# A change to a kernel

A Trainium2 kernel in raw Bass. Each change is traced through the code before it is run; then its result is given, and at the end why.

## The inputs

From the reference program:

~~~python
kernel_name = 'mk_conv_attn_hybrid_d2_conv_nchw512_r4_565495'
~~~

The reference program's inputs, by name, type and shape:

~~~text
x: float32 [8, 128, 16, 16]
L0_conv_wq: float32 [64, 128]
L0_conv_bq: float32 [64]
L0_conv_wk: float32 [64, 128]
L0_conv_bk: float32 [64]
L0_conv_wv: float32 [128, 128]
L0_conv_wkm: float32 [1, 128]
L0_conv_bkm: float32 [1]
L0_conv_gamma: float32 [1]
L1_attn_q_w: float32 [128, 128]
L1_attn_q_b: float32 [128]
L1_attn_k_w: float32 [128, 128]
L1_attn_k_b: float32 [128]
L1_attn_v_w: float32 [128, 128]
L1_attn_v_b: float32 [128]
L1_attn_out_w: float32 [128, 128]
L1_attn_out_b: float32 [128]
L1_ffn_router_w: float32 [128, 8]
L1_ffn_w1: float32 [8, 128, 256]
L1_ffn_w2: float32 [8, 256, 128]
L1_ffn_w3: float32 [8, 128, 256]
~~~

## The kernel

This version passes the check below. Parts that the changes do not touch are left out, as marked.

~~~python
from contextlib import ExitStack
import numpy as np
import concourse.bass as bass
from concourse import mybir
ALU = mybir.AluOpType
ACT = mybir.ActivationFunctionType
AX = mybir.AxisListType
F32 = mybir.dt.float32
BF16 = mybir.dt.bfloat16
I32 = mybir.dt.int32
U32 = mybir.dt.uint32
P = 128
B = 8
N = 256
T = N // P
NT = B * T
TOKENS = B * N
PROJ = 64
H = 8
D = P // H
E = 8
F = 256
FK = F // P
TOP_K = 2
LN_EPS = 1e-5
DEN_EPS = 1e-6
CAP = TOKENS + P
DUMMY = E * CAP
BLOCKS = TOP_K * TOKENS // P + E - 1
ROW = P + 2
W_COL, DEST_COL = P, P + 1
SKIP = 1 << 20
READ = 8
RING = 12
PARTS = 6
(BANK_CQK, BANK_CV, BANK_SIM, BANK_PT, BANK_CO, BANK_XT, BANK_QK, BANK_V, BANK_AT, BANK_Y, BANK_X2T, BANK_LOG,
 BANK_RANK) = 0, 2, 1, 0, 2, 3, 4, 5, 3, 5, 7, 7, 7
BANK_SC = 6
WARM_MATMULS = 16
VECTOR_SHARE = 3
STEPS = B + 12
C_ID = 0
C_COS = C_ID + P
C_EXPERT = C_COS + B * H
C_ECAP = C_EXPERT + E
C_HALF = C_ECAP + E
C_TURN = C_HALF + T
C_TURN_ROW = C_TURN + 1
C_END = C_TURN_ROW + 1
V_QB, V_KB, V_CQB, V_CKB, V_GAMMA, V_END = range(6)
T_ROW, T_EXPERT = range(2)
def constants():
# ... lines 53 to 62 left out
    before = np.triu(np.ones((P, P), np.float32), 1)
    both = np.concatenate([before, np.ones((P, P), np.float32)], axis=1)
    dest = (np.arange(TOP_K)[None, None, :] * TOKENS + np.arange(P)[:, None, None] * NT
            + np.arange(NT)[None, :, None])
    return f, both, dest.reshape(P, NT * TOP_K).astype(np.int32)
def hybrid_block(nc, x_ch, x_tok, w_conv, w_lin, w_router, w13, w2, vecs, bias_rows, cst_f, cst_tri, cst_dest,
                 out):
    ctx = ExitStack()
    with ctx:
        def sb(name, shape, dt=F32):
            return ctx.enter_context(nc.sbuf_tensor(name, shape, dt))
        def sem(name):
            return ctx.enter_context(nc.semaphore(name))
        rows_x = nc.dram_tensor("rows_x", [E * CAP + P, ROW], F32, kind="Internal").ap()
        rows_y = nc.dram_tensor("rows_y", [TOP_K * TOKENS, P], F32, kind="Internal").ap()
        X = sb("X", [P, B, N])
        XT = sb("XT", [P, B, T, P])
        WC = sb("WC", [P, 2 * (PROJ + 1) + P])
        WL = sb("WL", [P, 4 * P])
        WR = sb("WR", [P, E])
        W13 = sb("W13", [P, E * 2 * F])
        W2 = sb("W2", [P, E * FK * P])
        VEC = sb("VEC", [P, V_END])
        BR = sb("BR", [65, 2 * P])
        CF = sb("CF", [P, C_END])
        TRI32 = sb("TRI32", [P, 2 * P])
        TRI = sb("TRI", [P, 2 * P], BF16)
        DEST = sb("DEST", [P, NT * TOP_K], I32)
        wq, wk, wv = WC[:, 0:PROJ + 1], WC[:, PROJ + 1:2 * PROJ + 2], WC[:, 2 * PROJ + 2:]
        lq, lk, lv, lo = (WL[:, n * P:(n + 1) * P] for n in range(4))
        ident = CF[:, C_ID:C_ID + P]
        b_part = [sb(f"b_part{n}", [65, 2 * P], BF16) for n in range(3)]
        b_rest = [sb(f"b_rest{n}", [65, 2 * P]) for n in range(2)]
        BIAS = sb("BIAS", [65, 2 * P], BF16)
        ONES = sb("ONES", [65, P], BF16)
# ... lines 98 to 112 left out
        ve1 = sb("ve1", [P, 2, T])
        rs1 = sb("rs1", [P, 2, T])
        xn = sb("xn", [P, 2, T, P])
        xnT = sb("xnT", [P, 2, N])
        qT = sb("qT", [P, 2, N])
        kT = sb("kT", [P, B, N])
        vt = sb("vt", [P, B, T * P])
        qk = sb("qk", [P, 2, B, N])
        den = sb("den", [P, 2, T * H])
        denm = sb("denm", [P, 2, T * H])
        dinv = sb("dinv", [P, 2, T * H])
        sco = sb("sco", [P, 2, B, T * H])
        num = sb("num", [P, 2, B, T * P])
        attT = sb("attT", [P, 2, N])
        t2 = sb("t2", [P, NT, P])
        st2 = sb("st2", [P, 2, T, 6])
        mv2 = sb("mv2", [P, 2, T, 2])
        ve2 = sb("ve2", [P, 2, T])
        rs2 = sb("rs2", [P, 2, T])
# ... lines 132 to 165 left out
        WB = sb("WB", [P, 2, 2 * F])
# ... lines 167 to 169 left out
        ps = ctx.enter_context(nc.psum_tensor("ps", [P, 8, 512], F32))
# ... lines 171 to 178 left out
        ps_v = bank(BANK_V)[:, 0:T * P].rearrange("p (t c) -> p t c", t=T)
        ps_sc = bank(BANK_SC)[:, 0:B * T * H].rearrange("p (j g) -> p j g", j=B)
        ps_aT = bank(BANK_AT)[:, 0:N]
        ps_y = bank(BANK_Y)[:, 0:T * P].rearrange("p (t c) -> p t c", t=T)
        ps_x2T = bank(BANK_X2T)[:, 0:N]
# ... lines 184 to 217 left out
        rs1_done = sem("rs1_done")
        xn_done = sem("xn_done")
        xT_done = sem("xT_done")
        xT_read = sem("xT_read")
        lqk_done = sem("lqk_done")
        lqk_read = sem("lqk_read")
        lv_done = sem("lv_done")
        lv_read = sem("lv_read")
        qk_done = sem("qk_done")
        qkv_done = sem("qkv_done")
        sc_done = sem("sc_done")
        sco_done = sem("sco_done")
        num_done = sem("num_done")
        aT_done = sem("aT_done")
        aT_read = sem("aT_read")
        y_done = sem("y_done")
        t2_done = sem("t2_done")
        gsc_done = sem("gsc_done")
        ve2_done = sem("ve2_done")
# ... lines 237 to 247 left out
        scattered = sem("scattered")
        cnt_done = sem("cnt_done")
        pad_row_done = sem("pad_row_done")
        steer_done = sem("steer_done")
        table_turned = sem("table_turned")
        table_done = sem("table_done")
        pads_stored = sem("pads_stored")
        rinv_done = sem("rinv_done")
        den_done = sem("den_done")
        denm_done = sem("denm_done")
        dinv_done = sem("dinv_done")
        eg1_done = sem("eg1_done")
        wfirst_done = sem("wfirst_done")
        mask_done = sem("mask_done")
        base_done = sem("base_done")
        where_done = sem("where_done")
        st1_done = sem("st1_done")
        mv1_done = sem("mv1_done")
        st2_done = sem("st2_done")
# ... lines 267 to 277 left out
        yb_done_pe = sem("yb_done_pe")
        yb_done = sem("yb_done")
        yb_stored = [sem(f"yb_stored{n}") for n in range(RING)]
        y1_loaded = [sem(f"y1_loaded{n}") for n in range(PARTS)]
        y2_loaded = [sem(f"y2_loaded{n}") for n in range(PARTS)]
        sum_done = sem("sum_done")
        out_stored = sem("out_stored")
        block = ctx.enter_context(nc.Block())
        rows_y_v = rows_y.rearrange("(c p t) d -> c p t d", c=TOP_K, p=P)
        def on_vector(i):
            return (i + 1) // VECTOR_SHARE
        def vector_shares(n):
            return sum(on_vector(i) > 0 for i in range(n))
        def nums(n):
            return sum(1 + i.bit_length() for i in range(n))
        def run_step(step, *stages):
            for stage, lag, *which in stages:
                if 0 <= step - lag < B:
                    stage(step - lag, *which)
        def pad_lists(eng, experts):
            eng.wait_ge(pad_row_done, 1)
            held = [eng.alloc_register(f"pad_row{e}") for e in experts]
            eng.reg_load(held, pad_row[0:1, experts[0]:experts[-1] + 1])
            for reg in held:
                row = eng.snap(reg, min_val=0, max_val=DUMMY - P)
                eng.dma_start(rows_x[bass.ds(row, P), :], pad[:, :]).then_inc(pads_stored, 16)
        def table_reader(eng, line, most):
            sets = [[eng.alloc_register(f"line{line}_{half}_{n}") for n in range(READ)] for half in range(2)]
            def read(s):
                held = sets[s // READ % 2]
                if s % READ == 0:
                    m = min(READ, BLOCKS - s)
                    eng.reg_load(held[0:m], table[line:line + 1, s:s + m])
                return eng.snap(held[s % READ], min_val=0, max_val=most)
            return read
        @block.sync
        def _(sp):
# ... lines 315 to 356 left out
        def _(pool):
            pool.memset(pad[:, 0:DEST_COL], 0.0).then_inc(pad_ready, 1)
            pool.memset(pad[:, DEST_COL:ROW].bitcast(I32), SKIP).then_inc(pad_ready, 1)
            pool.wait_ge(ld_dest, 16)
            pool.tensor_copy(xrow[:, :, :, DEST_COL].bitcast(I32).rearrange("p t c -> p (t c)"),
                             DEST[:, :]).then_inc(dest_ready, 1)
            def rstd_lin(i):
                pool.wait_ge(ve1_done, i + 1)
                if i >= 2:
                    pool.wait_ge(xn_done, 2 * (i - 1))
                pool.tensor_tensor(rs1[:, i % 2, :], ve1[:, i % 2, :], CF[:, C_HALF:C_HALF + T], ALU.pow).then_inc(rs1_done, 1)
            def rstd_ffn(i):
                pool.wait_ge(ve2_done, i + 1)
                if i >= 2:
                    pool.wait_ge(xrow_done, 2 * (i - 1))
                pool.tensor_tensor(rs2[:, i % 2, :], ve2[:, i % 2, :], CF[:, C_HALF:C_HALF + T], ALU.pow).then_inc(rs2_done, 1)
            def products(i):
                pool.wait_ge(lqk_read, 2 * (i + 1))
                if i >= 2:
                    pool.wait_ge(sc_done, i - 1)
                a = on_vector(i)
                pool.tensor_tensor(qk[:, i % 2, a:i + 1, :], kT[:, a:i + 1, :],
                                   qT[:, i % 2, :].unsqueeze(1).broadcast_to([P, i + 1 - a, N]), ALU.mult).then_inc(qk_done, 1)
            def scatter(i, t):
                pool.wait_ge(slot_done, i + 1)
                pool.wait_ge(w_done, 2 * (i + 1))
                pool.wait_ge(xrow_done, 2 * (i + 1))
                pool.wait_ge(dest_ready, 1)
                for c in range(TOP_K):
                    g = (i * T + t) * TOP_K + c
                    pool.indirect_dma_start(rows_x, bass.IndirectOffsetOnAxis(ap=slot[:, g:g + 1], axis=0),
                                            xrow[:, i * T + t, c, :], None, bounds_check=DUMMY + P - 1,
                                            oob_is_err=False).then_inc(scattered, 16)
            for step in range(STEPS):
                run_step(step, (scatter, 9, 0), (scatter, 9, 1), (rstd_lin, 2), (rstd_ffn, 6), (products, 3))
            last_row = pool.to_reg(TOP_K * TOKENS - 1)
            for s in range(BLOCKS):
                n = s % RING
                pool.wait_ge(yb_done, s + 1)
                pool.indirect_dma_start(
                    rows_y, bass.IndirectOffsetOnAxis(ap=xb[:, n, DEST_COL:ROW].bitcast(I32), axis=0),
                    yb[:, n, :], None, bounds_check=last_row, oob_is_err=False).then_inc(yb_stored[n], 16)
        @block.scalar
        def _(act):
            act.wait_ge(ld_vec, 16)
            act.mul(cqb8[:, :], VEC[0:PROJ + 1, V_CQB:V_CQB + 1], PROJ ** -0.5).then_inc(cqb_ready, 1)
            def conv_qk(i):
                b = i % 2
                act.wait_ge(cqk_done, i + 1)
                if i == 0:
                    act.wait_ge(cqb_ready, 1)
                if i >= 2:
                    act.wait_ge(sim_done, i - 1)
                act.activation(cq[:, b, :], ps_cqk[0:PROJ + 1, 0, :], ACT.Identity, bias=cqb8[:, :],
                               scale=PROJ ** -0.5).then_inc(cqk_read, 1)
                act.activation(ck[:, b, :], ps_cqk[0:PROJ + 1, 1, :], ACT.Identity,
                               bias=VEC[0:PROJ + 1, V_CKB:V_CKB + 1]).then_inc(cqk_read, 1)
            def conv_v(i):
                act.wait_ge(cv_done, i + 1)
                if i >= 2:
                    act.wait_ge(co_done, i - 1)
                act.activation(cv[:, i % 2, :, :], ps_cv, ACT.Copy).then_inc(cv_read, 1)
            def conv_exp(i):
                b = i % 2
                act.wait_ge(max_done, i + 1)
                if i >= 2:
                    act.wait_ge(pT_done, i - 1)
                    act.wait_ge(gsc_done, i - 1)
                for t in range(T):
                    act.activation(prob[:, b, t, :], ps_sim[:, t, :], ACT.Exp, bias=nmax[:, b, t:t + 1],
                                   accum_out=rsum[:, b, t:t + 1]).then_inc(exp_done, 1)
            def conv_pT(i):
                act.wait_ge(pT_done, i + 1)
                if i >= 2:
                    act.wait_ge(co_done, i - 1)
                act.activation(probT[:, i % 2, :, :], ps_pT, ACT.Copy).then_inc(pT_read, 1)
            def lin_xT(i):
                act.wait_ge(xT_done, i + 1)
                if i >= 2:
                    act.wait_ge(lv_done, i - 1)
                act.activation(xnT[:, i % 2, :], ps_xT, ACT.Copy).then_inc(xT_read, 1)
            def lin_qk(i):
                act.wait_ge(lqk_done, i + 1)
                if i >= 2:
                    act.wait_ge(qk_done, i - 1)
                if vector_shares(max(i - 1, 0)) > 0:
                    act.wait_ge(qkv_done, vector_shares(i - 1))
                act.activation(qT[:, i % 2, :], ps_qk[:, 0, :], ACT.Relu, bias=VEC[:, V_QB:V_QB + 1]).then_inc(lqk_read, 1)
                act.activation(kT[:, i, :], ps_qk[:, 1, :], ACT.Relu, bias=VEC[:, V_KB:V_KB + 1]).then_inc(lqk_read, 1)
            def lin_v(i):
                act.wait_ge(lv_done, i + 1)
                act.activation(vt[:, i, :].rearrange("p (t c) -> p t c", t=T), ps_v, ACT.Copy).then_inc(lv_read, 1)
            def lin_aT(i):
                act.wait_ge(aT_done, i + 1)
                if i >= 2:
                    act.wait_ge(y_done, i - 1)
                act.activation(attT[:, i % 2, :], ps_aT, ACT.Copy).then_inc(aT_read, 1)
            def route_xT(i):
                act.wait_ge(x2T_done, i + 1)
                if i >= 2:
                    act.wait_ge(log_done, i - 1)
                act.activation(x2T[:, i % 2, :], ps_x2T, ACT.Copy).then_inc(x2T_read, 1)
            def route_exp(i):
                act.wait_ge(gap_done, i + 1)
                if i >= 2:
                    act.wait_ge(w_done, 2 * (i - 1))
                act.activation(eg[:, i % 2, :], gap[:, i % 2, :], ACT.Exp).then_inc(eg_done, 1)
            for step in range(STEPS):
                run_step(step, (route_xT, 8), (conv_qk, 1), (lin_qk, 4), (conv_v, 1), (lin_v, 5), (lin_aT, 6), (conv_pT, 2),
                         (lin_xT, 3), (route_exp, 8), (conv_exp, 1))
            act.activation(warm[:, :], cqb8[:, :], ACT.Silu)
            act.wait_ge(pad_ready, 2)
            pad_lists(act, range(E // 2, E))
            def turned_x(s):
                act.wait_ge(xbT_done, s + 1)
                if s >= 3:
                    act.wait_ge(gu_done, s - 2)
                act.activation(xbT[:, s % 3, :], ps_xbT, ACT.Copy).then_inc(xbT_read, 1)
            def silu(s):
                act.wait_ge(gu_done, s + 1)
                if s >= 2:
                    act.wait_ge(hid_done, s - 1)
                act.activation(gate[:, s % 2, :], ps_gu[s % 2][:, 0:F], ACT.Silu).then_inc(gate_done, 1)
# ... lines 480 to 485 left out
        def _(pe):
            bank_users = {}
            def bank_free(bank_number, read, count):
                if bank_number in bank_users:
                    pe.wait_ge(*bank_users[bank_number])
                bank_users[bank_number] = (read, count)
            def conv_proj_qk(i):
                if i == 0:
                    pe.wait_ge(ld_conv, 16)
                pe.wait_ge(ld_x[i], 32)
                bank_free(BANK_CQK, cqk_read, 2 * (i + 1))
                pe.matmul(ps_cqk[0:PROJ + 1, 0, :], wq, X[:, i, :], start=True, stop=True)
                pe.matmul(ps_cqk[0:PROJ + 1, 1, :], wk, X[:, i, :], start=True, stop=True).then_inc(cqk_done, 1)
            def conv_proj_v(i):
                pe.wait_ge(ld_x[i], 32)
                bank_free(BANK_CV, cv_read, i + 1)
                for t in range(T):
                    last = pe.matmul(ps_cv[:, t, :], X[:, i, t * P:(t + 1) * P], wv, start=True, stop=True)
                last.then_inc(cv_done, 1)
            def conv_scores(i):
                b = i % 2
                pe.wait_ge(cqk_read, 2 * (i + 1))
                bank_free(BANK_SIM, exp_done, 2 * (i + 1))
                for t in range(T):
                    last = pe.matmul(ps_sim[:, t, :], cq[:, b, t * P:(t + 1) * P], ck[:, b, :], start=True, stop=True)
                last.then_inc(sim_done, 1)
            def conv_turn(i):
                if i == 0:
                    pe.wait_ge(ld_cst, 16)
                pe.wait_ge(exp_done, 2 * (i + 1))
                bank_free(BANK_PT, pT_read, i + 1)
                for k in range(T):
                    for t in range(T):
                        last = pe.transpose(ps_pT[:, k, t * P:(t + 1) * P], prob[:, i % 2, t, k * P:(k + 1) * P], ident)
                last.then_inc(pT_done, 1)
            def conv_out(i):
                b = i % 2
                pe.wait_ge(pT_read, i + 1)
                pe.wait_ge(cv_read, i + 1)
                bank_free(BANK_CO, t1_done, 2 * (i + 1))
                for t in range(T):
                    for k in range(T):
                        last = pe.matmul(ps_co[:, t, :], probT[:, b, k, t * P:(t + 1) * P], cv[:, b, k, :],
                                         start=(k == 0), stop=(k == T - 1))
                last.then_inc(co_done, 1)
            def lin_turn(i):
                pe.wait_ge(xn_done, 2 * (i + 1))
                bank_free(BANK_XT, xT_read, i + 1)
                for t in range(T):
                    last = pe.transpose(ps_xT[:, t * P:(t + 1) * P], xn[:, i % 2, t, :], ident)
                last.then_inc(xT_done, 1)
            def lin_proj_qk(i):
                if i == 0:
                    pe.wait_ge(ld_lin, 32)
                    pe.wait_ge(bias_ready, 1)
                pe.wait_ge(xT_read, i + 1)
                bank_free(BANK_QK, lqk_read, 2 * (i + 1))
                pe.matmul(ps_qk[:, 0, :], lq, xnT[:, i % 2, :], start=True, stop=True)
                pe.matmul(ps_qk[:, 1, :], lk, xnT[:, i % 2, :], start=True, stop=True).then_inc(lqk_done, 1)
            def lin_proj_v(i):
                pe.wait_ge(xT_read, i + 1)
                bank_free(BANK_V, lv_read, i + 1)
                for t in range(T):
                    pe.matmul(ps_v[:, t, :], xnT[:, i % 2, t * P:(t + 1) * P], lv, start=True, stop=False)
                    last = pe.matmul(ps_v[:, t, :], ONES[:, :], vb_row, start=False, stop=True)
                last.then_inc(lv_done, 1)
            def lin_scores(i, share):
                first, end = ((0, on_vector(i)), (on_vector(i), i + 1))[share]
                if first == end:
                    return
                if share == 0:
                    pe.wait_ge(qkv_done, vector_shares(i + 1))
                else:
                    pe.wait_ge(qk_done, i + 1)
                if i >= 1:
                    pe.wait_ge(sco_done, i)
                for j in range(first, end):
                    heads = CF[:, C_COS + (i - j) * H:C_COS + (i - j + 1) * H]
                    for t in range(T):
                        last = pe.matmul(ps_sc[:, j, t * H:(t + 1) * H], qk[:, i % 2, j, t * P:(t + 1) * P], heads,
                                         start=True, stop=True)
                if share == 1:
                    last.then_inc(sc_done, 1)
            def lin_out_turn(i):
                pe.wait_ge(num_done, nums(i + 1))
                bank_free(BANK_AT, aT_read, i + 1)
                for t in range(T):
                    last = pe.transpose(ps_aT[:, t * P:(t + 1) * P], num[:, i % 2, 0, t * P:(t + 1) * P], ident)
                last.then_inc(aT_done, 1)
            def lin_out(i):
                pe.wait_ge(aT_read, i + 1)
                bank_free(BANK_Y, t2_done, i + 1)
                for t in range(T):
                    pe.matmul(ps_y[:, t, :], attT[:, i % 2, t * P:(t + 1) * P], lo, start=True, stop=False)
                    last = pe.matmul(ps_y[:, t, :], ONES[:, :], ob_row, start=False, stop=True)
                last.then_inc(y_done, 1)
            def route_turn(i):
                pe.wait_ge(xrow_done, 2 * (i + 1))
                bank_free(BANK_X2T, x2T_read, i + 1)
                for t in range(T):
                    last = pe.transpose(ps_x2T[:, t * P:(t + 1) * P], xrow[:, i * T + t, 0, 0:P], ident)
                last.then_inc(x2T_done, 1)
            def route_logits(i):
                pe.wait_ge(x2T_read, i + 1)
                bank_free(BANK_LOG, topi_done, 2 * (i + 1))
                for t in range(T):
                    last = pe.matmul(ps_log[:, t, :], x2T[:, i % 2, t * P:(t + 1) * P], WR[:, :], start=True, stop=True)
                last.then_inc(log_done, 1)
            def route_rank(i):
                pe.wait_ge(hits_done, 3 * (i + 1))
                bank_free(BANK_RANK, base_done, i + 1)
                pe.wait_ge(tri_ready, 1)
                for t in range(T):
                    pe.matmul(ps_rank[:, t, :], TRI[:, 0:P], hits[:, i % 2, t, :], start=True, stop=False)
                    last = pe.matmul(ps_rank[:, t, :], TRI[:, P:2 * P], seen[:, i * T + t, :], start=False, stop=True)
                last.then_inc(rank_done, 1)
            for step in range(STEPS):
                run_step(step, (lin_proj_qk, 4), (lin_proj_v, 5), (route_rank, 9), (conv_proj_v, 1), (lin_out_turn, 6),
                         (conv_turn, 2), (conv_scores, 1), (route_logits, 8), (lin_out, 6), (lin_turn, 3), (conv_out, 2),
                         (lin_scores, 4, 0), (conv_proj_qk, 0), (lin_scores, 4, 1), (route_turn, 7))
            pe.wait_ge(slot_done, B)
            pe.matmul(ps_cnt, TRI[:, P:2 * P], seen[:, NT, :], start=True, stop=True).then_inc(cnt_done, 1)
            pe.wait_ge(steer_done, 2)
            pe.transpose(ps_table, steer[:, :], CF[0:BLOCKS, C_ID:C_ID + BLOCKS]).then_inc(table_turned, 1)
            def turn_x(s):
                if s >= 1:
                    pe.wait_ge(xbT_read, s)
                pe.wait_ge(xb_loaded[s % RING], 16 * (s // RING + 1))
                pe.transpose(ps_xbT, xb[:, s % RING, 0:P], ident).then_inc(xbT_done, 1)
            def gate_up(s, e):
                if s >= 2:
                    pe.wait_ge(hid_done, s - 1)
                pe.wait_ge(xbT_read, s + 1)
                pe.wait_ge(wb_done, s + 1)
                for k in range(2 * FK):
                    last = pe.matmul(ps_gu[s % 2][:, k * P:(k + 1) * P], WB[:, s % 2, k * P:(k + 1) * P], xbT[:, s % 3, :],
                                     start=True, stop=True)
                last.then_inc(gu_done, 1)
            def down(s, e):
                if s >= 1:
                    pe.wait_ge(yb_done, s)
                pe.wait_ge(hid_done, s + 1)
                for k in range(FK):
                    last = pe.matmul(ps_yb, hid[:, s % 3, k * P:(k + 1) * P], W2[:, bass.ds(e * (FK * P) + k * P, P)],
                                     start=(k == 0), stop=(k == FK - 1))
                last.then_inc(yb_done_pe, 1)
# ... lines 632 to 648 left out
        def _(dv):
            links = [0]
            def link(ins):
                links[0] += 1
                ins.then_inc(dve, 1)
                dv.wait_ge(dve, links[0])
# ... lines 655 to 672 left out
            dv.wait_ge(ld_cst, 16)
            def conv_max(i):
                dv.wait_ge(sim_done, i + 1)
                if i >= 2:
                    dv.wait_ge(exp_done, 2 * (i - 1))
                dv.tensor_reduce(nmax[:, i % 2, :], ps_sim, AX.X, ALU.max, negate=True).then_inc(max_done, 1)
            def conv_inverse(i):
                dv.wait_ge(exp_done, 2 * (i + 1))
                dv.reciprocal(rinv[:, i % 2, :], rsum[:, i % 2, :]).then_inc(rinv_done, 1)
            def conv_scale(i):
                dv.wait_ge(rinv_done, i + 1)
                dv.tensor_scalar(gsc[:, i % 2, :], rinv[:, i % 2, :], VEC[:, V_GAMMA:V_GAMMA + 1], None, ALU.mult)\
                  .then_inc(gsc_done, 1)
            def conv_add(i):
                dv.wait_ge(co_done, i + 1)
                dv.wait_ge(ld_x[i], 32)
                dv.wait_ge(gsc_done, i + 1)
                for t in range(T):
                    dv.scalar_tensor_tensor(out=t1[:, i, t, :], in0=ps_co[:, t, :], scalar=gsc[:, i % 2, t:t + 1],
                                            in1=XT[:, i, t, :], op0=ALU.mult, op1=ALU.add).then_inc(t1_done, 1)
            def lin_stats(i):
                dv.wait_ge(t1_done, 2 * (i + 1))
                for t in range(T):
                    dv.bn_stats(st1[:, i % 2, t, :], t1[:, i, t, :]).then_inc(st1_done, 1)
            def lin_moments(i):
                dv.wait_ge(st1_done, 2 * (i + 1))
                if i >= 2:
                    dv.wait_ge(xn_done, 2 * (i - 1))
                for t in range(T):
                    dv.bn_aggr(mv1[:, i % 2, t, :], st1[:, i % 2, t, :]).then_inc(mv1_done, 1)
            def lin_eps(i):
                dv.wait_ge(mv1_done, 2 * (i + 1))
                if i >= 2:
                    dv.wait_ge(rs1_done, i - 1)
                dv.tensor_scalar(ve1[:, i % 2, :], mv1[:, i % 2, :, 1], LN_EPS, None, ALU.add).then_inc(ve1_done, 1)
            def lin_norm(i):
                dv.wait_ge(rs1_done, i + 1)
                if i >= 2:
                    dv.wait_ge(xT_done, i - 1)
                for t in range(T):
                    dv.tensor_scalar(xn[:, i % 2, t, :], t1[:, i, t, :], mv1[:, i % 2, t, 0:1],
                                     rs1[:, i % 2, t:t + 1], ALU.subtract, ALU.mult).then_inc(xn_done, 1)
            def lin_products(i):
                a = on_vector(i)
                if a > 0:
                    dv.wait_ge(lqk_read, 2 * (i + 1))
                    dv.wait_ge(sc_done, i - 1)
                    dv.tensor_tensor(qk[:, i % 2, 0:a, :], kT[:, 0:a, :],
                                     qT[:, i % 2, :].unsqueeze(1).broadcast_to([P, a, N]), ALU.mult)\
                      .then_inc(qkv_done, 1)
            def lin_sum(i):
                dv.wait_ge(sc_done, i + 1)
                dv.tensor_reduce(den[:, i % 2, :], ps_sc[:, 0:i + 1, :].rearrange("p j g -> p g j"), AX.X, ALU.add)\
                  .then_inc(den_done, 1)
            def lin_floor(i):
                dv.wait_ge(den_done, i + 1)
                dv.tensor_scalar(denm[:, i % 2, :], den[:, i % 2, :], DEN_EPS, None, ALU.max).then_inc(denm_done, 1)
            def lin_inverse(i):
                dv.wait_ge(denm_done, i + 1)
                dv.reciprocal(dinv[:, i % 2, :], denm[:, i % 2, :]).then_inc(dinv_done, 1)
            def lin_weights(i):
                dv.wait_ge(dinv_done, i + 1)
                if i >= 2:
                    dv.wait_ge(num_done, nums(i - 1))
                dv.tensor_tensor(sco[:, i % 2, 0:i + 1, :], ps_sc[:, 0:i + 1, :],
                                 dinv[:, i % 2, :].unsqueeze(1).broadcast_to([P, i + 1, T * H]),
                                 ALU.mult).then_inc(sco_done, 1)
            def lin_values(i):
                dv.wait_ge(sco_done, i + 1)
                dv.wait_ge(lv_read, i + 1)
                if i >= 2:
                    dv.wait_ge(aT_done, i - 1)
                m, b = i + 1, i % 2
                w = sco[:, b, 0:m, :].rearrange("p j g -> p (j g)").unsqueeze(2).broadcast_to([P, m * T * H, D])
                dv.tensor_tensor(num[:, b, 0:m, :].rearrange("p j (g d) -> p (j g) d", d=D),
                                 vt[:, 0:m, :].rearrange("p j (g d) -> p (j g) d", d=D), w, ALU.mult)\
                  .then_inc(num_done, 1)
            def lin_fold(i, level):
                m = i + 1
                for _ in range(level):
                    m -= m // 2
                half = m // 2
                if half > 0:
                    b = i % 2
                    dv.wait_ge(num_done, nums(i) + 1 + level)
                    dv.tensor_tensor(num[:, b, 0:half, :], num[:, b, 0:half, :], num[:, b, m - half:m, :], ALU.add)\
                      .then_inc(num_done, 1)
            def lin_add(i):
                dv.wait_ge(y_done, i + 1)
                dv.tensor_tensor(t2[:, i * T:(i + 1) * T, :], ps_y, t1[:, i, :, :], ALU.add).then_inc(t2_done, 1)
            def route_stats(i):
                dv.wait_ge(t2_done, i + 1)
                for t in range(T):
                    dv.bn_stats(st2[:, i % 2, t, :], t2[:, i * T + t, :]).then_inc(st2_done, 1)
            def route_moments(i):
                dv.wait_ge(st2_done, 2 * (i + 1))
                if i >= 2:
                    dv.wait_ge(xrow_done, 2 * (i - 1))
                for t in range(T):
                    dv.bn_aggr(mv2[:, i % 2, t, :], st2[:, i % 2, t, :]).then_inc(mv2_done, 1)
            def route_eps(i):
                dv.wait_ge(mv2_done, 2 * (i + 1))
                if i >= 2:
                    dv.wait_ge(rs2_done, i - 1)
                dv.tensor_scalar(ve2[:, i % 2, :], mv2[:, i % 2, :, 1], LN_EPS, None, ALU.add).then_inc(ve2_done, 1)
            def route_norm(i):
                dv.wait_ge(rs2_done, i + 1)
                for t in range(T):
                    dv.tensor_scalar(xrow[:, i * T + t, :, 0:P],
                                     t2[:, i * T + t, :].unsqueeze(1).broadcast_to([P, TOP_K, P]),
                                     mv2[:, i % 2, t, 0:1], rs2[:, i % 2, t:t + 1], ALU.subtract, ALU.mult)\
                      .then_inc(xrow_done, 1)
            def route_top(i):
                dv.wait_ge(log_done, i + 1)
                for t in range(T):
                    dv.max(top[:, i % 2, t, :], ps_log[:, t, :]).then_inc(top_done, 1)
            def route_index(i):
                dv.wait_ge(top_done, 2 * (i + 1))
                for t in range(T):
                    dv.max_index(topi[:, i % 2, t, :], top[:, i % 2, t, :], ps_log[:, t, :]).then_inc(topi_done, 1)
                if i >= 2:
                    dv.wait_ge(eg_done, i - 1)
                dv.tensor_tensor(gap[:, i % 2, :], top[:, i % 2, :, 1], top[:, i % 2, :, 0], ALU.subtract)\
                  .then_inc(gap_done, 1)
            def route_mask(i):
                dv.wait_ge(topi_done, 2 * (i + 1))
                shape = [P, T, TOP_K, E]
                dv.tensor_tensor(mask[:, i % 2, :, :].rearrange("p (t c) e -> p t c e", c=TOP_K),
                                 CF[:, C_EXPERT:C_EXPERT + E].unsqueeze(1).unsqueeze(1).broadcast_to(shape),
                                 topi[:, i % 2, :, 0:TOP_K].unsqueeze(3).broadcast_to(shape), ALU.is_equal)\
                  .then_inc(mask_done, 1)
            def route_hits(i):
                dv.wait_ge(mask_done, i + 1)
                if i >= 2:
                    dv.wait_ge(rank_done, i - 1)
                m = mask[:, i % 2, :, :].rearrange("p (t c) e -> p t c e", c=TOP_K)
                dv.tensor_tensor(hits[:, i % 2, :, :], m[:, :, 0, :], m[:, :, 1, :], ALU.add).then_inc(hits_done, 1)
            def route_seen(i, t):
                dv.wait_ge(hits_done, 3 * i + 1 + t)
                n = i * T + t
                dv.tensor_tensor(seen[:, n + 1, :], seen[:, n, :], hits[:, i % 2, t, :], ALU.add)\
                  .then_inc(hits_done, 1)
            def route_sum(i):
                dv.wait_ge(eg_done, i + 1)
                dv.tensor_scalar(eg1[:, i % 2, :], eg[:, i % 2, :], 1.0, None, ALU.add).then_inc(eg1_done, 1)
            def route_first(i):
                dv.wait_ge(eg1_done, i + 1)
                dv.reciprocal(wfirst[:, i % 2, :], eg1[:, i % 2, :]).then_inc(wfirst_done, 1)
            def route_weights(i):
                dv.wait_ge(wfirst_done, i + 1)
                tiles = xrow[:, i * T:(i + 1) * T, :, :]
                dv.tensor_copy(tiles[:, :, 0, W_COL], wfirst[:, i % 2, :]).then_inc(w_done, 1)
                dv.tensor_tensor(tiles[:, :, 1, W_COL], eg[:, i % 2, :], wfirst[:, i % 2, :], ALU.mult).then_inc(w_done, 1)
            def route_base(i):
                dv.wait_ge(rank_done, i + 1)
                dv.tensor_tensor(base[:, i % 2, :, :], ps_rank,
                                 CF[:, C_ECAP:C_ECAP + E].unsqueeze(1).broadcast_to([P, T, E]), ALU.add)\
                  .then_inc(base_done, 1)
            def route_where(i):
                dv.wait_ge(base_done, i + 1)
                dv.tensor_tensor(where[:, i % 2, :, :].rearrange("p (t c) e -> p t c e", c=TOP_K),
                                 mask[:, i % 2, :, :].rearrange("p (t c) e -> p t c e", c=TOP_K),
                                 base[:, i % 2, :, :].unsqueeze(2).broadcast_to([P, T, TOP_K, E]), ALU.mult)\
                  .then_inc(where_done, 1)
            def route_slots(i):
                dv.wait_ge(where_done, i + 1)
                g = T * TOP_K
                with nc.allow_low_precision(reason="whole numbers below 2 ** 24, summed in float32"):
                    dv.tensor_reduce(slot[:, i * g:(i + 1) * g], where[:, i % 2, :, :], AX.X, ALU.add)\
                      .then_inc(slot_done, 1)
            for step in range(STEPS):
                run_step(step, (route_mask, 12), (lin_add, 10), (route_hits, 12), (conv_add, 6), (lin_fold, 9, 1), (lin_stats, 6),
                         (conv_inverse, 5), (route_stats, 10), (route_sum, 12), (route_seen, 12, 0), (lin_moments, 6),
                         (conv_scale, 5), (route_moments, 10), (route_seen, 12, 1), (lin_eps, 6), (route_first, 12),
                         (lin_fold, 9, 2), (lin_sum, 8), (route_eps, 10), (lin_floor, 8), (route_weights, 12),
                         (lin_inverse, 8), (lin_norm, 6), (lin_weights, 8), (route_base, 12), (lin_products, 7),
                         (route_where, 12), (lin_values, 8), (conv_max, 4), (route_slots, 12), (route_top, 11),
                         (route_norm, 10), (route_index, 11), (lin_fold, 8, 0))
            dv.wait_ge(cnt_done, 1)
            link(dv.tensor_copy(cnt[:, :], ps_cnt))
            dv.tensor_tensor(pad_row[:, :], cnt[0:1, :], CF[0:1, C_ECAP:C_ECAP + E], ALU.add).then_inc(pad_row_done, 1)
            link(dv.tensor_scalar(up[:, :], cnt[:, :], float(P - 1), None, ALU.add))
            link(dv.tensor_scalar(nbi[:, :], up[:, :], P.bit_length() - 1, None, ALU.logical_shift_right))
            link(dv.tensor_copy(nblk[:, :], nbi[:, :]))
            link(dv.tensor_tensor_scan(ends[:, :], one8[:, :], nblk[:, :], 0.0, ALU.mult, ALU.add))
            link(dv.tensor_scalar(past[:, :], ends[0:BLOCKS, :], CF[0:BLOCKS, C_TURN:C_TURN + 1], None, ALU.is_le))
            link(dv.tensor_tensor(skipped[:, :], past[:, :], nblk[0:BLOCKS, :], ALU.mult))
            link(dv.tensor_reduce(exp_f[:, :], past[:, :], AX.X, ALU.add))
            link(dv.tensor_reduce(first_f[:, :], skipped[:, :], AX.X, ALU.add))
            link(dv.tensor_scalar(rel_f[:, :], first_f[:, :], -float(P), CF[0:BLOCKS, C_TURN_ROW:C_TURN_ROW + 1],
                                  ALU.mult, ALU.add))
            link(dv.scalar_tensor_tensor(out=row_f[:, :], in0=exp_f[:, :], scalar=float(CAP), in1=rel_f[:, :],
                                         op0=ALU.mult, op1=ALU.add))
            dv.tensor_scalar(steer[:, T_ROW:T_ROW + 1], row_f[:, :], float(DUMMY), None, ALU.min).then_inc(steer_done, 1)
            dv.tensor_scalar(steer[:, T_EXPERT:T_EXPERT + 1], exp_f[:, :], float(E - 1), None, ALU.min)\
              .then_inc(steer_done, 1)
            dv.wait_ge(table_turned, 1)
            dv.tensor_copy(table[:, :], ps_table).then_inc(table_done, 1)
            def hidden(s):
                dv.wait_ge(gate_done, s + 1)
                if s >= 3:
                    dv.wait_ge(yb_done_pe, s - 2)
                dv.tensor_tensor(hid[:, s % 3, :], gate[:, s % 2, :], ps_gu[s % 2][:, F:2 * F], ALU.mult)\
                  .then_inc(hid_done, 1)
            def weights(s):
                if s >= 2:
                    dv.wait_ge(gu_done, s - 1)
                dv.tensor_copy(WB[:, s % 2, :], W13[:, bass.ds(experts[s] * (2 * F), 2 * F)]).then_inc(wb_done, 1)
                if s + 1 < BLOCKS:
                    experts.append(expert(s + 1))
            def weigh(s):
                n = s % RING
                dv.wait_ge(yb_done_pe, s + 1)
                if s >= RING:
                    dv.wait_ge(yb_stored[n], 16 * (s // RING))
                dv.tensor_scalar(yb[:, n, :], ps_yb, xb[:, n, W_COL:W_COL + 1], None, ALU.mult).then_inc(yb_done, 1)
            dv.wait_ge(ld_w13, 32)
            dv.wait_ge(table_done, 1)
# ... lines 891 to 899 left out
            for q in range(PARTS):
# ... lines 901 to 903 left out
                dv.wait_ge(y2_loaded[q], 16)
                dv.tensor_tensor(y2[:, a:b, :], y1[:, a:b, :], y2[:, a:b, :], ALU.add).then_inc(sum_done, 1)
def kernel(x, L0_conv_wq, L0_conv_bq, L0_conv_wk, L0_conv_bk, L0_conv_wv, L0_conv_wkm, L0_conv_bkm, L0_conv_gamma,
           L1_attn_q_w, L1_attn_q_b, L1_attn_k_w, L1_attn_k_b, L1_attn_v_w, L1_attn_v_b, L1_attn_out_w,
# ... lines 908 to 939 left out
    args = [nc.dram_tensor(n, a.shape, mybir.dt.from_np(a.dtype), kind="ExternalInput").ap()
            for n, a in arrays.items()]
    args.append(nc.dram_tensor("out_tok", (P, NT, P), F32, kind="ExternalOutput").ap())
# ... lines 943 to 947 left out
~~~

## The check

Each version is built for the chip and then run in the instruction-level simulator with its race detector on. The run must end, and the outputs must be finite and agree with the reference within bounds. A version can fail by a data race, a semaphore race, a deadlock, NaN or inf, wrong values, a read of memory that it has not written, or a refusal by the build. The simulator fills memory that was never written with NaN and refuses most reads of bytes that still belong to an earlier tile.

## Change 1, to the kernel above

~~~diff
--- before.py
+++ after.py
@@ -37,7 +37,7 @@
  BANK_RANK) = 0, 2, 1, 0, 2, 3, 4, 5, 3, 5, 7, 7, 7
 BANK_SC = 6
 WARM_MATMULS = 16
-VECTOR_SHARE = 3
+SPLIT_FROM = 3
 STEPS = B + 12
 C_ID = 0
 C_COS = C_ID + P
@@ -119,7 +119,6 @@
         vt = sb("vt", [P, B, T * P])
         qk = sb("qk", [P, 2, B, N])
         den = sb("den", [P, 2, T * H])
-        denm = sb("denm", [P, 2, T * H])
         dinv = sb("dinv", [P, 2, T * H])
         sco = sb("sco", [P, 2, B, T * H])
         num = sb("num", [P, 2, B, T * P])
@@ -224,7 +223,6 @@
         lv_done = sem("lv_done")
         lv_read = sem("lv_read")
         qk_done = sem("qk_done")
-        qkv_done = sem("qkv_done")
         sc_done = sem("sc_done")
         sco_done = sem("sco_done")
         num_done = sem("num_done")
@@ -254,7 +252,6 @@
         pads_stored = sem("pads_stored")
         rinv_done = sem("rinv_done")
         den_done = sem("den_done")
-        denm_done = sem("denm_done")
         dinv_done = sem("dinv_done")
         eg1_done = sem("eg1_done")
         wfirst_done = sem("wfirst_done")
@@ -284,12 +281,10 @@
         out_stored = sem("out_stored")
         block = ctx.enter_context(nc.Block())
         rows_y_v = rows_y.rearrange("(c p t) d -> c p t d", c=TOP_K, p=P)
-        def on_vector(i):
-            return (i + 1) // VECTOR_SHARE
-        def vector_shares(n):
-            return sum(on_vector(i) > 0 for i in range(n))
-        def nums(n):
-            return sum(1 + i.bit_length() for i in range(n))
+        def halves(i):
+            return ((0, i + 1),) if i < SPLIT_FROM else ((0, (i + 1) // 2), ((i + 1) // 2, i + 1))
+        def pieces(n):
+            return sum(len(halves(i)) for i in range(n))
         def run_step(step, *stages):
             for stage, lag, *which in stages:
                 if 0 <= step - lag < B:
@@ -370,13 +365,6 @@
                 if i >= 2:
                     pool.wait_ge(xrow_done, 2 * (i - 1))
                 pool.tensor_tensor(rs2[:, i % 2, :], ve2[:, i % 2, :], CF[:, C_HALF:C_HALF + T], ALU.pow).then_inc(rs2_done, 1)
-            def products(i):
-                pool.wait_ge(lqk_read, 2 * (i + 1))
-                if i >= 2:
-                    pool.wait_ge(sc_done, i - 1)
-                a = on_vector(i)
-                pool.tensor_tensor(qk[:, i % 2, a:i + 1, :], kT[:, a:i + 1, :],
-                                   qT[:, i % 2, :].unsqueeze(1).broadcast_to([P, i + 1 - a, N]), ALU.mult).then_inc(qk_done, 1)
             def scatter(i, t):
                 pool.wait_ge(slot_done, i + 1)
                 pool.wait_ge(w_done, 2 * (i + 1))
@@ -388,7 +376,7 @@
                                             xrow[:, i * T + t, c, :], None, bounds_check=DUMMY + P - 1,
                                             oob_is_err=False).then_inc(scattered, 16)
             for step in range(STEPS):
-                run_step(step, (scatter, 9, 0), (scatter, 9, 1), (rstd_lin, 2), (rstd_ffn, 6), (products, 3))
+                run_step(step, (scatter, 9, 0), (scatter, 9, 1), (rstd_lin, 2), (rstd_ffn, 6))
             last_row = pool.to_reg(TOP_K * TOKENS - 1)
             for s in range(BLOCKS):
                 n = s % RING
@@ -438,9 +426,7 @@
             def lin_qk(i):
                 act.wait_ge(lqk_done, i + 1)
                 if i >= 2:
-                    act.wait_ge(qk_done, i - 1)
-                if vector_shares(max(i - 1, 0)) > 0:
-                    act.wait_ge(qkv_done, vector_shares(i - 1))
+                    act.wait_ge(qk_done, pieces(i - 1))
                 act.activation(qT[:, i % 2, :], ps_qk[:, 0, :], ACT.Relu, bias=VEC[:, V_QB:V_QB + 1]).then_inc(lqk_read, 1)
                 act.activation(kT[:, i, :], ps_qk[:, 1, :], ACT.Relu, bias=VEC[:, V_KB:V_KB + 1]).then_inc(lqk_read, 1)
             def lin_v(i):
@@ -550,13 +536,10 @@
                     last = pe.matmul(ps_v[:, t, :], ONES[:, :], vb_row, start=False, stop=True)
                 last.then_inc(lv_done, 1)
             def lin_scores(i, share):
-                first, end = ((0, on_vector(i)), (on_vector(i), i + 1))[share]
-                if first == end:
+                if share >= len(halves(i)):
                     return
-                if share == 0:
-                    pe.wait_ge(qkv_done, vector_shares(i + 1))
-                else:
-                    pe.wait_ge(qk_done, i + 1)
+                first, end = halves(i)[share]
+                pe.wait_ge(qk_done, pieces(i) + share + 1)
                 if i >= 1:
                     pe.wait_ge(sco_done, i)
                 for j in range(first, end):
@@ -564,13 +547,16 @@
                     for t in range(T):
                         last = pe.matmul(ps_sc[:, j, t * H:(t + 1) * H], qk[:, i % 2, j, t * P:(t + 1) * P], heads,
                                          start=True, stop=True)
-                if share == 1:
+                if end == i + 1:
                     last.then_inc(sc_done, 1)
             def lin_out_turn(i):
-                pe.wait_ge(num_done, nums(i + 1))
                 bank_free(BANK_AT, aT_read, i + 1)
-                for t in range(T):
-                    last = pe.transpose(ps_aT[:, t * P:(t + 1) * P], num[:, i % 2, 0, t * P:(t + 1) * P], ident)
+                for share, (first, end) in enumerate(halves(i)):
+                    pe.wait_ge(num_done, pieces(i) + share + 1)
+                    for t in range(T):
+                        for j in range(first, end):
+                            last = pe.matmul(ps_aT[:, t * P:(t + 1) * P], num[:, i % 2, j, t * P:(t + 1) * P], ident,
+                                             start=(j == 0), stop=(j == i), is_transpose=True, skip_group_check=True)
                 last.then_inc(aT_done, 1)
             def lin_out(i):
                 pe.wait_ge(aT_read, i + 1)
@@ -712,51 +698,44 @@
                 for t in range(T):
                     dv.tensor_scalar(xn[:, i % 2, t, :], t1[:, i, t, :], mv1[:, i % 2, t, 0:1],
                                      rs1[:, i % 2, t:t + 1], ALU.subtract, ALU.mult).then_inc(xn_done, 1)
-            def lin_products(i):
-                a = on_vector(i)
-                if a > 0:
-                    dv.wait_ge(lqk_read, 2 * (i + 1))
+            def lin_products(i, share):
+                if share >= len(halves(i)):
+                    return
+                first, end = halves(i)[share]
+                dv.wait_ge(lqk_read, 2 * (i + 1))
+                if i >= 2:
                     dv.wait_ge(sc_done, i - 1)
-                    dv.tensor_tensor(qk[:, i % 2, 0:a, :], kT[:, 0:a, :],
-                                     qT[:, i % 2, :].unsqueeze(1).broadcast_to([P, a, N]), ALU.mult)\
-                      .then_inc(qkv_done, 1)
+                dv.tensor_tensor(qk[:, i % 2, first:end, :], kT[:, first:end, :],
+                                 qT[:, i % 2, :].unsqueeze(1).broadcast_to([P, end - first, N]), ALU.mult)\
+                  .then_inc(qk_done, 1)
             def lin_sum(i):
                 dv.wait_ge(sc_done, i + 1)
                 dv.tensor_reduce(den[:, i % 2, :], ps_sc[:, 0:i + 1, :].rearrange("p j g -> p g j"), AX.X, ALU.add)\
                   .then_inc(den_done, 1)
-            def lin_floor(i):
+            def lin_inverse(i):
                 dv.wait_ge(den_done, i + 1)
-                dv.tensor_scalar(denm[:, i % 2, :], den[:, i % 2, :], DEN_EPS, None, ALU.max).then_inc(denm_done, 1)
-            def lin_inverse(i):
-                dv.wait_ge(denm_done, i + 1)
-                dv.reciprocal(dinv[:, i % 2, :], denm[:, i % 2, :]).then_inc(dinv_done, 1)
+                dv.reciprocal(dinv[:, i % 2, :], den[:, i % 2, :]).then_inc(dinv_done, 1)
             def lin_weights(i):
                 dv.wait_ge(dinv_done, i + 1)
                 if i >= 2:
-                    dv.wait_ge(num_done, nums(i - 1))
-                dv.tensor_tensor(sco[:, i % 2, 0:i + 1, :], ps_sc[:, 0:i + 1, :],
-                                 dinv[:, i % 2, :].unsqueeze(1).broadcast_to([P, i + 1, T * H]),
-                                 ALU.mult).then_inc(sco_done, 1)
-            def lin_values(i):
+                    dv.wait_ge(num_done, pieces(i - 1))
+                dv.scalar_tensor_tensor(out=sco[:, i % 2, 0:i + 1, :],
+                                        in0=dinv[:, i % 2, :].unsqueeze(1).broadcast_to([P, i + 1, T * H]),
+                                        scalar=1.0 / DEN_EPS, in1=ps_sc[:, 0:i + 1, :],
+                                        op0=ALU.min, op1=ALU.mult).then_inc(sco_done, 1)
+            def lin_values(i, share):
+                if share >= len(halves(i)):
+                    return
+                first, end = halves(i)[share]
+                m, b = end - first, i % 2
                 dv.wait_ge(sco_done, i + 1)
                 dv.wait_ge(lv_read, i + 1)
                 if i >= 2:
                     dv.wait_ge(aT_done, i - 1)
-                m, b = i + 1, i % 2
-                w = sco[:, b, 0:m, :].rearrange("p j g -> p (j g)").unsqueeze(2).broadcast_to([P, m * T * H, D])
-                dv.tensor_tensor(num[:, b, 0:m, :].rearrange("p j (g d) -> p (j g) d", d=D),
-                                 vt[:, 0:m, :].rearrange("p j (g d) -> p (j g) d", d=D), w, ALU.mult)\
+                w = sco[:, b, first:end, :].rearrange("p j g -> p (j g)").unsqueeze(2).broadcast_to([P, m * T * H, D])
+                dv.tensor_tensor(num[:, b, first:end, :].rearrange("p j (g d) -> p (j g) d", d=D),
+                                 vt[:, first:end, :].rearrange("p j (g d) -> p (j g) d", d=D), w, ALU.mult)\
                   .then_inc(num_done, 1)
-            def lin_fold(i, level):
-                m = i + 1
-                for _ in range(level):
-                    m -= m // 2
-                half = m // 2
-                if half > 0:
-                    b = i % 2
-                    dv.wait_ge(num_done, nums(i) + 1 + level)
-                    dv.tensor_tensor(num[:, b, 0:half, :], num[:, b, 0:half, :], num[:, b, m - half:m, :], ALU.add)\
-                      .then_inc(num_done, 1)
             def lin_add(i):
                 dv.wait_ge(y_done, i + 1)
                 dv.tensor_tensor(t2[:, i * T:(i + 1) * T, :], ps_y, t1[:, i, :, :], ALU.add).then_inc(t2_done, 1)
@@ -841,13 +820,13 @@
                     dv.tensor_reduce(slot[:, i * g:(i + 1) * g], where[:, i % 2, :, :], AX.X, ALU.add)\
                       .then_inc(slot_done, 1)
             for step in range(STEPS):
-                run_step(step, (route_mask, 12), (lin_add, 10), (route_hits, 12), (conv_add, 6), (lin_fold, 9, 1), (lin_stats, 6),
+                run_step(step, (route_mask, 12), (lin_add, 10), (route_hits, 12), (conv_add, 6), (lin_stats, 6),
                          (conv_inverse, 5), (route_stats, 10), (route_sum, 12), (route_seen, 12, 0), (lin_moments, 6),
                          (conv_scale, 5), (route_moments, 10), (route_seen, 12, 1), (lin_eps, 6), (route_first, 12),
-                         (lin_fold, 9, 2), (lin_sum, 8), (route_eps, 10), (lin_floor, 8), (route_weights, 12),
-                         (lin_inverse, 8), (lin_norm, 6), (lin_weights, 8), (route_base, 12), (lin_products, 7),
-                         (route_where, 12), (lin_values, 8), (conv_max, 4), (route_slots, 12), (route_top, 11),
-                         (route_norm, 10), (route_index, 11), (lin_fold, 8, 0))
+                         (lin_sum, 8), (route_eps, 10), (route_weights, 12),
+                         (lin_inverse, 8), (lin_norm, 6), (lin_weights, 8), (route_base, 12), (lin_products, 7, 0),
+                         (route_where, 12), (lin_values, 8, 0), (lin_products, 7, 1), (conv_max, 4), (lin_values, 8, 1),
+                         (route_slots, 12), (route_top, 11), (route_norm, 10), (route_index, 11))
             dv.wait_ge(cnt_done, 1)
             link(dv.tensor_copy(cnt[:, :], ps_cnt))
             dv.tensor_tensor(pad_row[:, :], cnt[0:1, :], CF[0:1, C_ECAP:C_ECAP + E], ALU.add).then_inc(pad_row_done, 1)
~~~

### Trace

1. Hunks in order, without judgement.
 - `VECTOR_SHARE` becomes `SPLIT_FROM = 3`.
 - `denm`, `qkv_done` and `denm_done` are removed.
 - `on_vector`, `vector_shares` and `nums` give way to `halves` and `pieces`.
 - The gpsimd stage `products` is removed, along with its slot in the gpsimd loop.
 - Scalar `lin_qk` waits on `qk_done` at `pieces(i - 1)`.
 - PE `lin_scores` takes halves, in bank 6.
 - PE `lin_out_turn` sums over j in bank 3 (`ps_aT`) by transposing matmuls.
 - Vector: `lin_products` and `lin_values` are split by share, `lin_floor` and `lin_fold` are gone, `lin_inverse` reads `den`, and `lin_weights` becomes a `scalar_tensor_tensor`.
 - The vector schedule is rewritten.

2. Counts. `halves(0..2)` has one piece each and `halves(3..7)` has two. So `pieces(0)=0`, `pieces(1)=1`, `pieces(3)=3`, `pieces(4)=5`, `pieces(8)=13`. For i=3 the ranges are (0,2) and (2,4). For i=4 they are (0,2) and (2,5). For i=7 they are (0,4) and (4,8). Every range is non-empty and together they cover j=0..i.

3. Leftover names. Do any printed lines still use `on_vector`, `nums`, `denm` or `qkv_done`? All printed uses are in removed hunks, and the new lines use `halves` and `pieces`. The left-out ranges cannot be checked.

4. `qk`. `lin_products(i, share)` waits for `lqk_read >= 2(i+1)` and, from i=2, for `sc_done >= i-1`, which means scores i-2 have finished reading the same `qk` slot. PE waits for `qk_done >= pieces(i)+share+1`: 1 for i=0, 4 then 5 for i=3, 12 then 13 for i=7. Only the vector engine increments it, in the order of i and share. The scalar rewrite of `qT[i%2]` waits for `pieces(i-1)`, so products 0..i-2 are complete. For i=5 that is `pieces(4)=5`, which includes both halves of i=3. This is ordered.

5. `ps_sc`. PE waits for `sco_done >= i` before either share, so the readers of i-1 have finished. `sc_done` is incremented only by the share with `end == i + 1`, once per i, and PE matmuls complete in program order. `lin_sum` therefore starts after the last matmul, and there is no bank conflict in bank 6.

6. `den`, `dinv`, `sco`. `lin_sum(i)` starts after `sc_done(i)`, which itself came after `sco_done >= i`; weights i-1, and so inverse i-2 and weights i-2, are complete. The slot reuse of `den` and `dinv` is covered. `sco` waits for `num_done >= pieces(i-1)`, so all of values i-2 have read the old slot. `num` waits for `aT_done >= i-1`, so the PE has read slot i-2.

7. Operands of `scalar_tensor_tensor`: in0 is broadcast SBUF, in1 is the only PSUM input, and the output is SBUF. The one-PSUM-input limit is kept.

8. Does clamping after the reciprocal change values? For den in (0, eps) or above, min(1/den, 1e6) equals 1/max(den, eps). For den exactly 0 the reciprocal would be infinite, then clamped to 1e6 and multiplied by `ps_sc`. An exact zero needs no common positive component of the two Relu outputs over 16 channels, for every j. With i=0 there is only one j, so this is conceivable, but the inputs are not printed. A negative den would also differ; it depends on the cosine table, which lies in left-out lines. This remains a possible infinity on the way, not one proved from the text.

9. Could the schedule deadlock? At vector step i+8 the order is sum(i), inverse(i), weights(i), products(i+1,0), values(i,0), products(i+1,1), values(i,1). Scores i+1 need products i+1 and `sco_done >= i+1`, and weights(i) are issued earlier in that step. Products i+1 need `lqk_read` for i+1 and scores i-1, both upstream. Values i need `lv_read` for i, from PE step i+5, and `aT_done` for i-2, from PE step i+4. PE issues `lin_out_turn(i)` in step i+6, after scores i (step i+4) and scores i+1 (step i+5). While it waits for values i, the vector engine needs nothing later from PE: products(i+1,1) wait for `lqk_read` for i+1 and for scores i-1, both earlier. For `lin_qk(i)`, products i-2 sit in vector step i+5 and need conv_out i-1 (PE step i+1) and lin_out i-5 (PE step i+1), both earlier. No cycle appears.

10. Now `lin_out_turn`. `ps_aT = bank(BANK_AT)[:, 0:N]` is 256 fp32 columns of bank 3. The t=0 output is columns 0..127 and the t=1 output is columns 128..255, both on all 128 partitions. The loop is share outermost, then t, then j, with `start=(j == 0)`.

11. Run it for i=0: share 0, t=0, j=0 start; t=1, j=0 start. Nothing accumulates later, so both come out right. For i=2, range (0,3): t=0 runs j=0 (start), 1, 2 to the end; then t=1 runs j=0 (start), 1, 2. The t=0 group is closed before t=1 starts, and clearing bits leaves its data in place. That is also right, if fp32 transposing matmuls add.

12. Run it for i=3. Share 0, range (0,2): t=0 j=0 start, t=0 j=1 adds; the t=0 group is still open, since stop is only at j=3. Then t=1 j=0 with start=True, t=1 j=1 adds. Share 1, range (2,4): t=0 j=2 with start=False, t=0 j=3, t=1 j=2, t=1 j=3.

13. What do the written-bits say when t=0 j=2 arrives? The Trainium skill's PSUM page says a first matmul clears the bits of the whole 2 KiB bank on each quadrant it writes, not only its own columns. The t=1 j=0 start therefore cleared the bits of columns 0..127 while setting those of 128..255. A matmul without the flag overwrites where the bit is clear, so t=0 j=2 replaces num[0]+num[1] by num[2], and j=3 adds to that. The final t=0 columns hold num[2]+num[3]; the t=1 columns hold all four.

14. Does anything catch or repair it? `skip_group_check=True` suggests the group check is waived here, and the same page says the chip raises no error for such a clear. For i=7, t=0 loses j=0..3 and keeps j=4..7. All i from 3 to 7 are hit, on the first 128 tokens of each. `attT`, `ps_y`, `t2`, the routing and the output follow from these sums. If fp32 transposes did not add at all, the values would be wrong too, already at i=1.

15. Is the partial sum finite? Every operand is written before its `num_done` wait, so the loss is silent and finite. Bank 3 is handed over through `bank_free` before the first matmul, so no access conflict precedes it.

16. Weighing: the semaphore accounting and buffer reuse close, and no deadlock is seen. The lost t=0 partial sums for i>=3 occur on every schedule. An infinity from a zero denominator in `dinv` is possible and would be met earlier, but it depends on unseen inputs. The forecast is finite wrong values, with E as the alternative.

Verdict before the run: it gives wrong values (chance of passing: 4 in 100).

### Result

The version produced NaN or inf.

~~~text
NonfiniteError: dinv has 25 nonfinite elements, 1.220703125%
~~~

## Trying a fix

Step 8 named this fault. The 25 nonfinite elements of `dinv` are 1.2207% of 2048, one [128, 16] slot: `reciprocal` now reads unfloored `den`, and the later `min` comes too late. The floor must precede it. Step 13's overwritten partial sums need mending too.

~~~diff
--- before.py
+++ after.py
@@ -552,10 +552,10 @@
             def lin_out_turn(i):
                 bank_free(BANK_AT, aT_read, i + 1)
-                for share, (first, end) in enumerate(halves(i)):
-                    pe.wait_ge(num_done, pieces(i) + share + 1)
-                    for t in range(T):
+                for t in range(T):
+                    for share, (first, end) in enumerate(halves(i)):
+                        pe.wait_ge(num_done, pieces(i) + share + 1)
                         for j in range(first, end):
                             last = pe.matmul(ps_aT[:, t * P:(t + 1) * P], num[:, i % 2, j, t * P:(t + 1) * P], ident,
-                                             start=(j == 0), stop=(j == i), is_transpose=True, skip_group_check=True)
+                                             start=(j == 0), stop=(j == i))
                 last.then_inc(aT_done, 1)
             def lin_out(i):
@@ -713,6 +713,9 @@
                 dv.tensor_reduce(den[:, i % 2, :], ps_sc[:, 0:i + 1, :].rearrange("p j g -> p g j"), AX.X, ALU.add)\
                   .then_inc(den_done, 1)
+            def lin_floor(i):
+                dv.wait_ge(den_done, 2 * i + 1)
+                dv.tensor_scalar(den[:, i % 2, :], den[:, i % 2, :], DEN_EPS, None, ALU.max).then_inc(den_done, 1)
             def lin_inverse(i):
-                dv.wait_ge(den_done, i + 1)
+                dv.wait_ge(den_done, 2 * (i + 1))
                 dv.reciprocal(dinv[:, i % 2, :], den[:, i % 2, :]).then_inc(dinv_done, 1)
             def lin_weights(i):
@@ -824,5 +827,5 @@
                          (conv_inverse, 5), (route_stats, 10), (route_sum, 12), (route_seen, 12, 0), (lin_moments, 6),
                          (conv_scale, 5), (route_moments, 10), (route_seen, 12, 1), (lin_eps, 6), (route_first, 12),
-                         (lin_sum, 8), (route_eps, 10), (route_weights, 12),
+                         (lin_sum, 8), (route_eps, 10), (lin_floor, 8), (route_weights, 12),
                          (lin_inverse, 8), (lin_norm, 6), (lin_weights, 8), (route_base, 12), (lin_products, 7, 0),
                          (route_where, 12), (lin_values, 8, 0), (lin_products, 7, 1), (conv_max, 4), (lin_values, 8, 1),
~~~

The in-place floor makes every divisor at least `DEN_EPS`; `den_done` now counts two per i, sum then floor. With t outermost, each PSUM group closes before the next start, so no open sum loses its bits and the group check can stay on. Plain matmuls by `ident` add with certainty and still give the transpose. The remaining risks are small rounding in these products and a fault hidden in left-out lines. Neither weighs heavily. Chance of passing: 87 in 100.

The patched version passed the check.

The run confirms the floor and the closed PSUM groups together; neither hunk was tested alone, and the patched version was not run on a chip. The patch cures both faults. It gives up the removal of `lin_floor`, the transpose flag and an overlap: for i>=3, t=1's first share now waits behind `lin_values(i, 1)`. The `ALU.min` in `lin_weights` is now nearly idle. The floor could also write a tile of its own.

## Why change 1 failed

The deciding rule is the check's: a version fails by NaN or inf, and the stored intermediate counts, even where a later instruction bounds it. Before the change, `lin_floor` held every divisor at 1e-6 or more.

For a +inf at i=0, the arithmetic of change 1 gives 1e6 × 0 = 0, what the floor gives, so this failure is likely only the checker's objection.

The trace in hindsight. Step 8 reached the cause and then let it go: "conceivable, but the inputs are not printed". It never estimated the frequency. `D = P // H` gives 16 channels, both factors pass through `ACT.Relu`, and i=0 sums one j. With independent signs, no channel is positive in both with chance (3/4)^16, about 1%, or some 20 of 2048 elements. A zero was close to expected. The cosine table in the left-out lines likely matters little for that zero.

Step 15, "silent and finite", spoke only of the sums in bank 3 and did not cover `dinv`. Step 16 admitted that the infinity "would be met earlier" yet ranked wrong values first.

The second fault, steps 12 to 14, stands on the rule that step 13 took from the PSUM page. The NaN/inf stop came first, so its wrong values were never seen in a run. The patched version lacks it, because the loop over t is outermost. It uses plain matmuls, so step 14's doubt whether fp32 transposes add stays open.

To carry over. When a floor before a reciprocal is replaced by a clamp after it, check whether the divisor can be exactly zero, or so small that its reciprocal overflows, since the stored intermediate is checked too. Estimate how often from what makes the divisor, here the Relu factors and the channel count, before calling it remote.
